# A change to a kernel

A Trainium2 kernel in Tile for eight cores. Each change is traced through the code before it is run; then its result is given, and at the end why.

## The inputs

From the reference program:

~~~python
kernel_name = 'mk_adj_preln_d1_adj_r2_b7f4cd'
_drawn_inputs = setup_float32
def setup_float32(seed: int=0):
    np.random.seed(seed)
    _w = jnp.asarray
    def _rec_inputs():
        import jax
        import jax.numpy as jnp
        _gk = jax.random.key(0)
        x = -0.0005207 + 1.001 * jax.random.normal(jax.random.fold_in(_gk, 1), (4096, 128), jnp.float32)
        _a = jax.random.bernoulli(jax.random.fold_in(_gk, 2), 0.00195312, (4096, 4096))
        _a = jnp.logical_or(_a, jnp.swapaxes(_a, -1, -2))
        _a = jnp.logical_or(_a, jnp.eye(4096, dtype=bool))
        _af = _a.astype(jnp.float32)
        adj = _af
        return (x, adj)
    x, adj = _rec_inputs()
    def _L0_gnn_setup():
        import jax, jax.numpy as jnp
        import numpy as np
        N = 4096
        EMB = 128
        EDGE_P = 0.004
        LN_EPS = 1e-05
        def _layernorm(h, g, b):
            mu = jnp.mean(h, axis=-1, keepdims=True)
            var = jnp.mean(jnp.square(h - mu), axis=-1, keepdims=True)
            return (h - mu) * jax.lax.rsqrt(var + LN_EPS) * g + b
        key = jax.random.key(0)
        ks = jax.random.split(key, 10)
        x = jax.random.normal(ks[0], (N, EMB), dtype=jnp.float32)
        adj = (jax.random.uniform(ks[1], (N, N)) < EDGE_P).astype(jnp.float32)
        adj = jnp.fill_diagonal(adj, 1.0, inplace=False)
        s = 1.0 / np.sqrt(EMB)
        W1 = jax.random.normal(ks[2], (EMB, EMB), dtype=jnp.float32) * s
        b1 = jax.random.normal(ks[3], (EMB,), dtype=jnp.float32) * s
        W2 = jax.random.normal(ks[4], (EMB, EMB), dtype=jnp.float32) * s
        b2 = jax.random.normal(ks[5], (EMB,), dtype=jnp.float32) * s
        W3 = jax.random.normal(ks[6], (EMB, EMB), dtype=jnp.float32) * s
        b3 = jax.random.normal(ks[7], (EMB,), dtype=jnp.float32) * s
        ones = jnp.ones((EMB,), jnp.float32)
        zeros = jnp.zeros((EMB,), jnp.float32)
        return {'x': x, 'adj': adj, 'W1': W1, 'b1': b1, 'W2': W2, 'b2': b2, 'W3': W3, 'b3': b3, 'g1': ones, 'be1': zeros, 'g2': ones, 'be2': zeros, 'g3': ones, 'be3': zeros}
    _L0_gnn_all = _L0_gnn_setup()
    _L0_gnn_in = {k: v for k, v in _L0_gnn_all.items() if k in ('W1', 'b1', 'W2', 'b2', 'W3', 'b3', 'g1', 'be1', 'g2', 'be2', 'g3', 'be3')}
    del _L0_gnn_all
    return {'x': x, 'adj': adj, 'L0_gnn_W1': _L0_gnn_in['W1'], 'L0_gnn_b1': _L0_gnn_in['b1'], 'L0_gnn_W2': _L0_gnn_in['W2'], 'L0_gnn_b2': _L0_gnn_in['b2'], 'L0_gnn_W3': _L0_gnn_in['W3'], 'L0_gnn_b3': _L0_gnn_in['b3'], 'L0_gnn_g1': _L0_gnn_in['g1'], 'L0_gnn_be1': _L0_gnn_in['be1'], 'L0_gnn_g2': _L0_gnn_in['g2'], 'L0_gnn_be2': _L0_gnn_in['be2'], 'L0_gnn_g3': _L0_gnn_in['g3'], 'L0_gnn_be3': _L0_gnn_in['be3']}
def setup_float32(seed=0):
    import zlib
    import numpy as np
    out = dict(_drawn_inputs(seed))
    spreads = {'L0_gnn_g1': (1.0, 0.2),
     'L0_gnn_be1': (0.0, 0.1),
     'L0_gnn_g2': (1.0, 0.2),
     'L0_gnn_be2': (0.0, 0.1),
     'L0_gnn_g3': (1.0, 0.2),
     'L0_gnn_be3': (0.0, 0.1)}
    factors = {}
    for name, (base, spread) in spreads.items():
        noise = np.random.default_rng([zlib.crc32(name.encode()), seed]).standard_normal(out[name].shape)
        drawn = base * np.exp(spread * noise) if base else spread * noise
        out[name] = jnp.asarray(drawn.astype(out[name].dtype))
    for name, factor in factors.items():
        out[name] = (out[name] * factor).astype(out[name].dtype)
    return out
def setup_inputs():
    return {k: jnp.asarray(v).astype(jnp.bfloat16) for k, v in setup_float32(0).items()}
~~~

## The kernel

This version passes the check below.

~~~python
import concourse.bass as bass
import concourse.tile as tile
from concourse import mybir
F32 = mybir.dt.float32
BF16 = mybir.dt.bfloat16
ALU = mybir.AluOpType
ACTF = mybir.ActivationFunctionType
R = 8
NB = 4
E = 128
EPS = 1e-5
GROUPS = [list(range(8))]
BUFS = 7
DEG = {5: 0, 8: 1, 12: 2}
RSUM_DVE = (6, 7, 9, 11, 15)
RSUM_ACT = (12,)
ACT_EVAC = (0, 2, 4, 6, 8, 10, 12, 14)
EARLY = {11: (0, 0), 12: (1, 0), 13: (2, 0)}
ENGINES = {mybir.EngineType.PE, mybir.EngineType.DVE, mybir.EngineType.Activation, mybir.EngineType.Pool,
           mybir.EngineType.SP}
CORES = ("core_a", "core_b", "hbm")
def input_shard_spec():
    return {"x": (CORES, None), "adj": (CORES, None)}
def kernel(tc, ins, outs):
    nc = tc.nc
    P = "L0_gnn_"
    ins = {k: (v[:] if len(v.shape) == 1 else v[:, :]) for k, v in ins.items()}
    out = outs[0][:, :]
    adj_v = ins["adj"].rearrange("(b p) c -> b p c", b=NB)
    x_v = ins["x"].rearrange("(b p) e -> p b e", b=NB)
    with tc.sbuf_pool(name="sb", bufs=1) as sb, \
         tc.sbuf_pool(name="adjp", bufs=BUFS) as adjp, \
         tc.psum_pool(name="pst", bufs=3) as pst, \
         tc.psum_pool(name="psa", bufs=1) as psa, \
         tc.psum_pool(name="psm", bufs=1) as psm:
        def S(shape, dt, name):
            return sb.tile(shape, dt, name=name)
        adj_sb = [None] * 16
        junk = S([128, 1024], BF16, "junk")
        junka = S([128, 1024], BF16, "junka")
        part = S([128, 16], F32, "part")
        x_sb = S([128, NB, E], BF16, "x_sb")
        W = [S([128, E], BF16, f"w{l}") for l in range(3)]
        bb = [S([128, E], BF16, f"bb{l}") for l in range(3)]
        gcol = [S([128, 1], BF16, f"gc{l}") for l in range(2)]
        bcol = [S([128, 1], BF16, f"bc{l}") for l in range(2)]
        grow = [S([128, E], BF16, f"gr{l}") for l in range(3)]
        brow = [S([128, E], BF16, f"br{l}") for l in range(3)]
        def row(name):
            return ins[P + name].unsqueeze(0).to_broadcast([128, E])
        def col(name):
            return ins[P + name].unsqueeze(1)
        recv = [[S([128, R, E], BF16, f"rv{l}_{b}") for b in range(NB)] for l in range(3)]
        fin = [S([64, R, 2, E], BF16, f"fin{b}") for b in range(NB)]
        shared = [t[:] for r_ in recv for t in r_] + [t[:] for t in fin]
        ov = out.rearrange("(r b p q) e -> b p r q e", r=R, b=NB, q=2)
        adjT = [S([128, R * NB, 128], BF16, f"adjT{b}") for b in range(NB)]
        deg4, sqd4, dinv4, epsd4, epsdd4 = [S([128, NB], F32, n) for n in ("deg", "sqd", "dinv", "epsd", "epsdd")]
        deg, sqd, dinv, epsd, epsd2 = [[t[:, b:b + 1] for b in range(NB)] for t in (deg4, sqd4, dinv4, epsd4, epsdd4)]
        res = [None] * NB
        bd = [[None] * NB, [None] * NB]
        bed = [[None] * NB, [None] * NB]
        xo = [None] * NB
        Wf, bf = [None, None], [None, None]
        def lhs(a, r, b):
            return adjT[a][:, NB * r + b, :]
        with tc.collective(replica_groups=GROUPS, shared_outs=shared, sems=17) as cc, \
             tc.manual_schedule(engines=ENGINES):
            def exchange(dst, src, k):
                inc = cc.remote_dma_broadcast_einops(
                    dst, src, remote_sem=cc.sems[k], repeat="R p f -> S p R f")
                cc.wait_inc(cc.sems[k], inc, acquire=[dst])
            wz = S([128, 512], BF16, "wz")
            nc.vector.memset(wz[:], 0.0)
            wp = psa.tile([128, 512], F32, name="wp", tag="acc2")
            def warm_pe(n):
                for _ in range(n):
                    nc.tensor.matmul(wp[:], lhsT=wz[:, :128], rhs=wz[:], start=True, stop=True)
            idb = S([128, 128], BF16, "idb")
            nc.gpsimd.memset(idb[:], 0.0)
            nc.gpsimd.affine_select(out=idb[:], in_=idb[:], compare_op=ALU.not_equal, fill=1.0,
                                    base=0, pattern=[[-1, 128]], channel_multiplier=1)
            b1r = S([128, E], BF16, "b1r")
            nc.gpsimd.memset(b1r[:], 0.0)
            oner = S([128, 128], BF16, "oner")
            nc.gpsimd.memset(oner[:], 1.0)
            ones = S([128, 1], BF16, "ones")
            nc.vector.memset(ones[:], 1.0)
            epsc = S([128, 1], F32, "epsc")
            nc.vector.memset(epsc[:], EPS)
            def load(k):
                adj_sb[k] = adjp.tile([128, 1024], BF16, name="adj", tag="adj")
                nc.sync.dma_start(out=adj_sb[k][:], in_=adj_v[k // 4, :, k % 4 * 1024:(k % 4 + 1) * 1024])
            def late_loads():
                for l in range(2):
                    nc.sync.dma_start(out=W[l + 1][:], in_=ins[P + f"W{l+2}"])
                    nc.sync.dma_start(out=gcol[l][:], in_=col(f"g{l+1}"))
                    nc.sync.dma_start(out=bcol[l][:], in_=col(f"be{l+1}"))
                    nc.sync.dma_start(out=bb[l + 1][:], in_=row(f"b{l+2}"))
                for l in range(3):
                    nc.sync.dma_start(out=grow[l][:], in_=row(f"g{l+1}"))
                    nc.sync.dma_start(out=brow[l][:], in_=row(f"be{l+1}"))
            warm = S([128, 1], F32, "warm")
            nc.scalar.activation(warm[:], epsc[:], ACTF.Sqrt)
            h0 = S([128, NB, E], BF16, "h0")
            h0t = S([128, NB, 128], BF16, "h0t")
            st0 = S([128, NB, 6], F32, "st0")
            mv0 = S([128, NB, 2], F32, "mv0")
            rs0 = S([128, NB], F32, "rs0")
            nm0 = S([128, 1], F32, "nm0")
            def l0_stats():
                for b in range(NB):
                    nc.vector.bn_stats(st0[:, b, :], x_sb[:, b, :])
                for b in range(NB):
                    nc.vector.bn_aggr(mv0[:, b, :], st0[:, b, :])
            def l0_sqrt():
                nc.scalar.activation(rs0[:], mv0[:, :, 1], ACTF.Sqrt, bias=epsc[:])
            def l0_norm():
                nc.vector.reciprocal(rs0[:], rs0[:])
                nc.vector.scalar_tensor_tensor(nm0[:], mv0[:, 3, 0:1], -1.0, rs0[:, 3:4], op0=ALU.mult, op1=ALU.mult)
                for b in range(3):
                    eng = nc.vector if b < 2 else nc.gpsimd
                    eng.tensor_scalar(h0[:, b, :], x_sb[:, b, :], mv0[:, b, 0:1], rs0[:, b:b + 1],
                                      op0=ALU.subtract, op1=ALU.mult)
            def l0_norm3():
                nc.scalar.activation(h0[:, 3, :], x_sb[:, 3, :], ACTF.Identity, bias=nm0[:], scale=rs0[:, 3:4])
            def l0_t():
                pt = psa.tile([128, NB, 128], BF16, name="l0t", tag="acc0")
                for b in range(NB):
                    nc.tensor.transpose(pt[:, b, :], h0[:, b, :], idb[:])
                nc.vector.tensor_scalar(h0t[:], pt[:], 0.0, None, op0=ALU.max)
            h1 = [None] * NB
            def l0_mm():
                pm = psa.tile([128, NB, E], F32, name="l0m", tag="acc3")
                for b in range(NB):
                    nc.tensor.matmul(pm[:, b, :], lhsT=oner[:], rhs=b1r[:], start=True, stop=False)
                    nc.tensor.matmul(pm[:, b, :], lhsT=h0t[:, b, :], rhs=W[0][:], start=False, stop=True)
                    h1[b] = pm[:, b, :]
            cen = S([128, 128], BF16, "cen")
            G, bcb = [None, None], [None, None]
            def fold_prep(l):
                gcf = S([128, 1], F32, f"gcf{l}")
                nc.vector.tensor_copy(gcf[:], gcol[l][:])
                bcb[l] = S([128, 128], BF16, f"bcb{l}")
                nc.vector.tensor_copy(bcb[l][:], bcol[l][:].to_broadcast([128, 128]))
                G[l] = S([128, E], BF16, f"G{l}")
                nc.vector.tensor_scalar(G[l][:], W[l + 1][:], gcf[:], None, op0=ALU.mult)
            def fold(l):
                pm = pst.tile([128, 2, E], F32, name="pmf", tag="u")
                nc.tensor.matmul(pm[:, 0, :], lhsT=cen[:], rhs=G[l][:], start=True, stop=True)
                nc.tensor.matmul(pm[:, 1, :], lhsT=bcb[l][:], rhs=W[l + 1][:], start=True, stop=True)
                Wf[l] = S([128, E], BF16, f"wf{l}")
                nc.scalar.copy(Wf[l][:], pm[:, 0, :])
                bf[l] = S([128, E], F32, f"bf{l}")
                nc.vector.tensor_tensor(bf[l][:], pm[:, 1, :], bb[l + 1][:], op=ALU.add)
            def mk_bd(l, b):
                bd[l][b] = S([128, E], F32, f"bd{l}_{b}")
                nc.gpsimd.tensor_scalar(bd[l][b][:], bf[l][:], dinv[b], None, op0=ALU.mult)
            def mk_bed(l, b):
                bed[l][b] = S([128, E], F32, f"bed{l}_{b}")
                nc.gpsimd.tensor_scalar(bed[l][b][:], brow[l][:], sqd[b], None, op0=ALU.mult)
            def mk_xo(b):
                xo[b] = S([128, E], F32, f"xo{b}")
                nc.gpsimd.tensor_tensor(xo[b][:], x_sb[:, b, :], brow[2][:], op=ALU.add)
            def rsum_dve(k):
                nc.vector.tensor_scalar(junk[:], adj_sb[k][:], 1.0, 0.0, op0=ALU.mult, op1=ALU.add,
                                        accum_out=part[:, k:k + 1])
            def trans(k):
                b, c = divmod(k, 4)
                pt = pst.tile([128, 8, 128], BF16, name="ptr", tag="u")
                for g in range(8):
                    nc.tensor.transpose(pt[:, g, :], adj_sb[k][:, 128 * g:128 * g + 128], idb[:])
                dst = adjT[b][:, 8 * c:8 * c + 8, :]
                if k in ACT_EVAC:
                    nc.scalar.copy(dst, pt[:])
                else:
                    nc.vector.tensor_copy(dst, pt[:])
                if k in (7, 9, 11):
                    rsum_dve(k)
                if k in RSUM_ACT:
                    nc.scalar.activation(junka[:], adj_sb[k][:], ACTF.Copy, accum_out=part[:, k:k + 1])
            pr = psm.tile([128, NB], F32, name="pr")
            on_pe = [k for k in range(16) if k not in RSUM_DVE + RSUM_ACT]
            def rows(k):
                if k not in on_pe:
                    return
                b, c = divmod(k, 4)
                mine = [j for j in on_pe if j // 4 == b]
                for g in range(8 * c, 8 * c + 8):
                    nc.tensor.matmul(pr[:, b:b + 1], lhsT=adjT[b][:, g, :], rhs=ones[:],
                                     start=(k == mine[0] and g == 8 * c), stop=(k == mine[-1] and g == 8 * c + 7))
            def degree(b):
                ks = range(4 * b, 4 * b + 4)
                if all(k in on_pe for k in ks):
                    nc.vector.tensor_copy(deg[b], pr[:, b:b + 1])
                elif not any(k in on_pe for k in ks):
                    nc.vector.tensor_reduce(deg[b], part[:, 4 * b:4 * b + 4], axis=mybir.AxisListType.X, op=ALU.add)
                else:
                    d = [part[:, k:k + 1] for k in ks if k not in on_pe]
                    if len(d) == 1:
                        nc.vector.tensor_tensor(deg[b], pr[:, b:b + 1], d[0], op=ALU.add)
                    else:
                        if len(d) == 3:
                            nc.vector.tensor_tensor(d[0], d[0], d[2], op=ALU.add)
                        nc.vector.scalar_tensor_tensor(deg[b], pr[:, b:b + 1], d[0], d[1], op0=ALU.add, op1=ALU.add)
                nc.scalar.activation(sqd[b], deg[b], ACTF.Sqrt)
            def send0(b):
                nc.vector.reciprocal(dinv[b], sqd[b])
                hs = S([128, E], BF16, f"hs0_{b}")
                nc.vector.tensor_scalar(hs[:], h1[b], dinv[b], None, op0=ALU.mult)
                exchange(recv[0][b][:], hs[:], b)
            def make_layer(l):
                acc = [None] * NB
                def agg(a, b, rs=range(R)):
                    if b == 0 and rs[0] == 0:
                        acc[a] = psa.tile([128, E], F32, name=f"acc{a}", tag=f"acc{a}")
                    for r in rs:
                        nc.tensor.matmul(acc[a][:], lhsT=lhs(a, r, b), rhs=recv[l][b][:, r, :],
                                         start=(b == 0 and r == 0), stop=(b == NB - 1 and r == R - 1))
                return acc, agg
            warm_pe(6)
            nc.gpsimd.tensor_scalar(cen[:], idb[:], 1.0 / E, None, op0=ALU.subtract)
            for k in range(BUFS):
                load(k)
                if k == 1:
                    nc.sync.dma_start(out=x_sb[:], in_=x_v)
                elif k == 4:
                    nc.sync.dma_start(out=W[0][:], in_=ins[P + "W1"])
                    nc.sync.dma_start(out=b1r[0:1, :], in_=ins[P + "b1"].unsqueeze(0))
            l0_stats()
            def mk_res0(b):
                res[b] = S([128, E], F32, f"res0_{b}")
                nc.scalar.mul(res[b][:], h1[b], sqd[b])
            for k in range(16):
                if k == 15:
                    rsum_dve(15)
                trans(k)
                if k == 0:
                    l0_sqrt()
                elif k == 1:
                    l0_norm()
                elif k == 2:
                    l0_norm3()
                if k >= 2:
                    rows(k - 2)
                if k == 4:
                    l0_t()
                elif k == 5:
                    l0_mm()
                if k + BUFS - 2 < 16 and k >= 2:
                    load(k + BUFS - 2)
                if k in DEG:
                    degree(DEG[k])
                if k - 1 in DEG:
                    send0(DEG[k - 1])
                if k == 6:
                    rsum_dve(6)
                if k == 11:
                    acc, agg = make_layer(0)
                if k in EARLY:
                    agg(*EARLY[k])
            late_loads()
            agg(0, 1)
            rows(14)
            degree(3)
            send0(3)
            for b in (3, 0, 1, 2):
                mk_res0(b)
            agg(1, 1)
            agg(2, 1)
            fold_prep(0)
            fold_prep(1)
            agg(0, 2)
            agg(1, 2)
            fold(0)
            fold(1)
            nc.vector.tensor_scalar(epsd4[:], deg4[:], EPS, None, op0=ALU.mult)
            nc.vector.tensor_tensor(epsdd4[:], deg4[:], epsd4[:], op=ALU.mult)
            agg(3, 0)
            def epi_y(l, a, acc):
                y[a] = S([128, E], F32 if l == 2 else BF16, f"y{l}_{a}")
                nc.vector.scalar_tensor_tensor(y[a][:], acc[a][:], 0.0, res[a][:], op0=ALU.max, op1=ALU.add)
            def epi_stats(l, a):
                st = S([128, 6], F32, f"st{l+1}_{a}")
                mv[a] = S([128, 2], F32, f"mv{l+1}_{a}")
                rp[a] = S([128, 1], F32, f"rp{l}_{a}")
                nc.vector.bn_stats(st[:], y[a][:])
                return lambda: nc.vector.bn_aggr(mv[a][:], st[:])
            def epi_t(l, a):
                yt[a] = S([128, 128], BF16, f"yt{l}_{a}")
                pt = pst.tile([128, 128], BF16, name="pt", tag="u")
                nc.tensor.transpose(pt[:], y[a][:], idb[:])
                nc.scalar.copy(yt[a][:], pt[:])
                nc.scalar.activation(rp[a][:], mv[a][:, 1:2], ACTF.Sqrt, bias=epsd2[a], scale=deg[a])
            def epi_rcp(a):
                nc.vector.reciprocal(rp[a][:], rp[a][:])
            def epi_mm(l, a):
                pm = pst.tile([128, E], F32, name="pm", tag="u")
                nc.tensor.matmul(pm[:], lhsT=yt[a][:], rhs=Wf[l][:], start=True, stop=True)
                hs = S([128, E], BF16, f"hs{l+1}_{a}")
                nc.vector.scalar_tensor_tensor(hs[:], pm[:], rp[a][:], bd[l][a][:], op0=ALU.mult, op1=ALU.add)
                exchange(recv[l + 1][a][:], hs[:], (l + 1) * NB + a)
            def epi_res(l, a):
                ds = S([128, 1], F32, f"ds{l}_{a}")
                nc.vector.tensor_scalar(ds[:], deg[a], rp[a][:], None, op0=ALU.mult)
                nm = S([128, 1], F32, f"nm{l}_{a}")
                nc.vector.tensor_scalar(nm[:], mv[a][:, 0:1], ds[:], -1.0, op0=ALU.mult, op1=ALU.mult)
                u = S([128, E], F32, f"u{l}_{a}")
                nc.scalar.activation(u[:], y[a][:], ACTF.Identity, bias=nm[:], scale=ds[:])
                t = S([128, E], F32, f"t{l}_{a}")
                nc.gpsimd.tensor_tensor(t[:], u[:], grow[l][:], op=ALU.mult)
                res[a] = S([128, E], F32, f"res{l+1}_{a}")
                nc.gpsimd.tensor_tensor(res[a][:], t[:], bed[l][a][:], op=ALU.add)
            def out_sqrt(a):
                nc.scalar.activation(rp[a][:], mv[a][:, 1:2], ACTF.Sqrt, bias=epsd[a])
            t2 = [S([128, E], F32, f"t2_{a}") for a in range(NB)]
            def out_t(a):
                nc.vector.scalar_tensor_tensor(t2[a][:], y[a][:], mv[a][:, 0:1], grow[2][:],
                                               op0=ALU.subtract, op1=ALU.mult)
            def out_o(a):
                o = S([128, E], BF16, f"o_{a}")
                nc.vector.scalar_tensor_tensor(o[:], t2[a][:], rp[a][:], xo[a][:], op0=ALU.mult, op1=ALU.add)
                n = 2 if a == NB - 1 else 1
                w = 64 // n
                for h in range(n):
                    k = 3 * NB + a + h
                    dst = fin[a][w * h:w * h + w, :, :, :]
                    inc = 0
                    for q in range(2):
                        inc += cc.remote_dma_broadcast_einops(
                            dst[:, :, q, :], o[2 * w * h + q:2 * w * (h + 1):2, :],
                            remote_sem=cc.sems[k], repeat="R p f -> S p R f")
                    cc.wait_inc(cc.sems[k], inc, acquire=[dst])
                    nc.sync.dma_start(out=ov[a, w * h:w * h + w], in_=dst)
            y, mv, rp, yt = [None] * NB, [None] * NB, [None] * NB, [None] * NB
            EXTRA = {1: (3, 1), 2: (2, 2), 3: (3, 2)}
            for l in range(2):
                if l:
                    acc, agg = make_layer(l)
                    for b in (0, 1):
                        for a in range(NB):
                            agg(a, b)
                            if b == 0:
                                if a == 0:
                                    epi_t(0, NB - 1)
                                elif a == 1:
                                    epi_rcp(NB - 1)
                                    epi_mm(0, NB - 1)
                            if b == 1:
                                epi_res(l - 1, a)
                if l == 0:
                    for b in range(NB):
                        mk_bd(0, b)
                for b in range(NB):
                    mk_bed(l, b)
                for a in range(NB):
                    if l:
                        agg(a, 2)
                    elif a:
                        agg(*EXTRA[a])
                    if a:
                        epi_t(l, a - 1)
                    agg(a, 3)
                    epi_y(l, a, acc)
                    if a:
                        epi_rcp(a - 1)
                    aggr = epi_stats(l, a)
                    if a:
                        epi_mm(l, a - 1)
                    aggr()
                for b in range(NB):
                    if l == 0:
                        mk_bd(1, b)
                    else:
                        mk_xo(b)
            acc, agg = make_layer(2)
            agg(0, 0)
            epi_t(1, NB - 1)
            agg(1, 0)
            epi_rcp(NB - 1)
            epi_mm(1, NB - 1)
            for a in range(NB):
                epi_res(1, a)
            agg(0, 1)
            agg(1, 1)
            agg(2, 0, range(3))
            agg(0, 2)
            agg(1, 2)
            agg(0, 3)
            epi_y(2, 0, acc)
            g0 = epi_stats(2, 0)
            agg(1, 3)
            g0()
            out_sqrt(0)
            epi_y(2, 1, acc)
            out_t(0)
            epi_rcp(0)
            g1 = epi_stats(2, 1)
            out_o(0)
            g1()
            out_sqrt(1)
            out_t(1)
            epi_rcp(1)
            out_o(1)
            for a in (2, 3):
                for b in range(NB):
                    agg(a, b, range(3 if a == 2 and b == 0 else 0, R))
                epi_y(2, a, acc)
                epi_stats(2, a)()
                out_sqrt(a)
                out_t(a)
                epi_rcp(a)
                out_o(a)
~~~

## The check

Each version is built for the chip and then run in the instruction-level simulator with its race detector on. The run must end, and the outputs must be finite and agree with the reference within bounds. A version can fail by a data race, a semaphore race, a deadlock, NaN or inf, wrong values, a read of memory that it has not written, or a refusal by the build. The simulator fills memory that was never written with NaN and refuses most reads of bytes that still belong to an earlier tile. Tile gives a tile its slot at its first write; tiles of one tag take their slots in the order in which the code first writes them, while other ready work may be reordered; a deadlock over slots is found when the kernel is built.

## Change 1, to the kernel above

~~~diff
--- before.py
+++ after.py
@@ -10,12 +10,10 @@
 E = 128
 EPS = 1e-5
 GROUPS = [list(range(8))]
-BUFS = 7
-DEG = {5: 0, 8: 1, 12: 2}
-RSUM_DVE = (6, 7, 9, 11, 15)
-RSUM_ACT = (12,)
+RSUM_DVE = (7, 10, 11, 15)
+RSUM_ACT = (6, 14)
 ACT_EVAC = (0, 2, 4, 6, 8, 10, 12, 14)
-EARLY = {11: (0, 0), 12: (1, 0), 13: (2, 0)}
+EARLY = {8: ((0, 0),), 9: ((1, 0),), 10: ((0, 1),), 11: ((1, 1),), 12: ((2, 0),), 13: ((2, 1),)}
 ENGINES = {mybir.EngineType.PE, mybir.EngineType.DVE, mybir.EngineType.Activation, mybir.EngineType.Pool,
            mybir.EngineType.SP}
 CORES = ("core_a", "core_b", "hbm")
@@ -29,7 +27,7 @@
     adj_v = ins["adj"].rearrange("(b p) c -> b p c", b=NB)
     x_v = ins["x"].rearrange("(b p) e -> p b e", b=NB)
     with tc.sbuf_pool(name="sb", bufs=1) as sb, \
-         tc.sbuf_pool(name="adjp", bufs=BUFS) as adjp, \
+         tc.sbuf_pool(name="adjp", bufs=16) as adjp, \
          tc.psum_pool(name="pst", bufs=3) as pst, \
          tc.psum_pool(name="psa", bufs=1) as psa, \
          tc.psum_pool(name="psm", bufs=1) as psm:
@@ -76,21 +74,28 @@
             def warm_pe(n):
                 for _ in range(n):
                     nc.tensor.matmul(wp[:], lhsT=wz[:, :128], rhs=wz[:], start=True, stop=True)
+            b1r = S([128, E], BF16, "b1r")
+            nc.gpsimd.memset(b1r[:], 0.0)
             idb = S([128, 128], BF16, "idb")
             nc.gpsimd.memset(idb[:], 0.0)
             nc.gpsimd.affine_select(out=idb[:], in_=idb[:], compare_op=ALU.not_equal, fill=1.0,
                                     base=0, pattern=[[-1, 128]], channel_multiplier=1)
-            b1r = S([128, E], BF16, "b1r")
-            nc.gpsimd.memset(b1r[:], 0.0)
             oner = S([128, 128], BF16, "oner")
             nc.gpsimd.memset(oner[:], 1.0)
             ones = S([128, 1], BF16, "ones")
             nc.vector.memset(ones[:], 1.0)
+            mhalf = S([128, 1], F32, "mhalf")
+            nc.vector.memset(mhalf[:], -0.5)
             epsc = S([128, 1], F32, "epsc")
             nc.vector.memset(epsc[:], EPS)
+            loads = [None] * 16
             def load(k):
                 adj_sb[k] = adjp.tile([128, 1024], BF16, name="adj", tag="adj")
-                nc.sync.dma_start(out=adj_sb[k][:], in_=adj_v[k // 4, :, k % 4 * 1024:(k % 4 + 1) * 1024])
+                loads[k] = nc.sync.dma_start(out=adj_sb[k][:], in_=adj_v[k // 4, :, k % 4 * 1024:(k % 4 + 1) * 1024])
+                if 5 <= k <= 14:
+                    tc.add_manual_dep(loads[k].ins, loads[k - 4].ins.name,
+                                      mybir.DependencyInfo(mybir.DependencyClass.Sync, mybir.DependencyReason.DATA),
+                                      reason="short load queue")
             def late_loads():
                 for l in range(2):
                     nc.sync.dma_start(out=W[l + 1][:], in_=ins[P + f"W{l+2}"])
@@ -100,6 +105,9 @@
                 for l in range(3):
                     nc.sync.dma_start(out=grow[l][:], in_=row(f"g{l+1}"))
                     nc.sync.dma_start(out=brow[l][:], in_=row(f"be{l+1}"))
+            nc.sync.dma_start(out=x_sb[:], in_=x_v)
+            nc.scalar.dma_start(out=W[0][:], in_=ins[P + "W1"])
+            nc.scalar.dma_start(out=b1r[0:1, :], in_=ins[P + "b1"].unsqueeze(0))
             warm = S([128, 1], F32, "warm")
             nc.scalar.activation(warm[:], epsc[:], ACTF.Sqrt)
             h0 = S([128, NB, E], BF16, "h0")
@@ -113,16 +121,13 @@
                     nc.vector.bn_stats(st0[:, b, :], x_sb[:, b, :])
                 for b in range(NB):
                     nc.vector.bn_aggr(mv0[:, b, :], st0[:, b, :])
-            def l0_sqrt():
+            def l0_norm():
                 nc.scalar.activation(rs0[:], mv0[:, :, 1], ACTF.Sqrt, bias=epsc[:])
-            def l0_norm():
                 nc.vector.reciprocal(rs0[:], rs0[:])
                 nc.vector.scalar_tensor_tensor(nm0[:], mv0[:, 3, 0:1], -1.0, rs0[:, 3:4], op0=ALU.mult, op1=ALU.mult)
                 for b in range(3):
-                    eng = nc.vector if b < 2 else nc.gpsimd
-                    eng.tensor_scalar(h0[:, b, :], x_sb[:, b, :], mv0[:, b, 0:1], rs0[:, b:b + 1],
-                                      op0=ALU.subtract, op1=ALU.mult)
-            def l0_norm3():
+                    nc.vector.tensor_scalar(h0[:, b, :], x_sb[:, b, :], mv0[:, b, 0:1], rs0[:, b:b + 1],
+                                            op0=ALU.subtract, op1=ALU.mult)
                 nc.scalar.activation(h0[:, 3, :], x_sb[:, 3, :], ACTF.Identity, bias=nm0[:], scale=rs0[:, 3:4])
             def l0_t():
                 pt = psa.tile([128, NB, 128], BF16, name="l0t", tag="acc0")
@@ -171,14 +176,14 @@
                 for g in range(8):
                     nc.tensor.transpose(pt[:, g, :], adj_sb[k][:, 128 * g:128 * g + 128], idb[:])
                 dst = adjT[b][:, 8 * c:8 * c + 8, :]
+                if k in RSUM_ACT:
+                    nc.scalar.activation(junka[:], adj_sb[k][:], ACTF.Copy, accum_out=part[:, k:k + 1])
                 if k in ACT_EVAC:
                     nc.scalar.copy(dst, pt[:])
+                elif k < 15:
+                    nc.vector.tensor_copy(dst, pt[:])
                 else:
-                    nc.vector.tensor_copy(dst, pt[:])
-                if k in (7, 9, 11):
-                    rsum_dve(k)
-                if k in RSUM_ACT:
-                    nc.scalar.activation(junka[:], adj_sb[k][:], ACTF.Copy, accum_out=part[:, k:k + 1])
+                    return lambda: nc.vector.tensor_copy(dst, pt[:])
             pr = psm.tile([128, NB], F32, name="pr")
             on_pe = [k for k in range(16) if k not in RSUM_DVE + RSUM_ACT]
             def rows(k):
@@ -189,23 +194,13 @@
                 for g in range(8 * c, 8 * c + 8):
                     nc.tensor.matmul(pr[:, b:b + 1], lhsT=adjT[b][:, g, :], rhs=ones[:],
                                      start=(k == mine[0] and g == 8 * c), stop=(k == mine[-1] and g == 8 * c + 7))
-            def degree(b):
-                ks = range(4 * b, 4 * b + 4)
-                if all(k in on_pe for k in ks):
+            def send0(b):
+                d = [part[:, k:k + 1] for k in range(4 * b, 4 * b + 4) if k not in on_pe]
+                if d:
+                    nc.vector.scalar_tensor_tensor(deg[b], pr[:, b:b + 1], d[0], d[1], op0=ALU.add, op1=ALU.add)
+                else:
                     nc.vector.tensor_copy(deg[b], pr[:, b:b + 1])
-                elif not any(k in on_pe for k in ks):
-                    nc.vector.tensor_reduce(deg[b], part[:, 4 * b:4 * b + 4], axis=mybir.AxisListType.X, op=ALU.add)
-                else:
-                    d = [part[:, k:k + 1] for k in ks if k not in on_pe]
-                    if len(d) == 1:
-                        nc.vector.tensor_tensor(deg[b], pr[:, b:b + 1], d[0], op=ALU.add)
-                    else:
-                        if len(d) == 3:
-                            nc.vector.tensor_tensor(d[0], d[0], d[2], op=ALU.add)
-                        nc.vector.scalar_tensor_tensor(deg[b], pr[:, b:b + 1], d[0], d[1], op0=ALU.add, op1=ALU.add)
-                nc.scalar.activation(sqd[b], deg[b], ACTF.Sqrt)
-            def send0(b):
-                nc.vector.reciprocal(dinv[b], sqd[b])
+                nc.gpsimd.tensor_tensor(dinv[b], deg[b], mhalf[:], op=ALU.pow)
                 hs = S([128, E], BF16, f"hs0_{b}")
                 nc.vector.tensor_scalar(hs[:], h1[b], dinv[b], None, op0=ALU.mult)
                 exchange(recv[0][b][:], hs[:], b)
@@ -218,60 +213,61 @@
                         nc.tensor.matmul(acc[a][:], lhsT=lhs(a, r, b), rhs=recv[l][b][:, r, :],
                                          start=(b == 0 and r == 0), stop=(b == NB - 1 and r == R - 1))
                 return acc, agg
-            warm_pe(6)
+            warm_pe(7)
             nc.gpsimd.tensor_scalar(cen[:], idb[:], 1.0 / E, None, op0=ALU.subtract)
-            for k in range(BUFS):
+            for k in range(16):
                 load(k)
+            late_loads()
+            l0_stats()
+            l0_norm()
+            acc, agg = make_layer(0)
+            def early(k):
+                for u in EARLY.get(k, ()):
+                    agg(*u)
+            for k in range(16):
+                if k == 11:
+                    rsum_dve(k)
+                if k == 15:
+                    rows(13)
+                    rsum_dve(15)
+                evac15 = trans(k)
+                if k == 10:
+                    rsum_dve(10)
                 if k == 1:
-                    nc.sync.dma_start(out=x_sb[:], in_=x_v)
+                    l0_t()
+                elif k == 2:
+                    rows(0)
+                elif k == 3:
+                    rows(1)
+                    l0_mm()
                 elif k == 4:
-                    nc.sync.dma_start(out=W[0][:], in_=ins[P + "W1"])
-                    nc.sync.dma_start(out=b1r[0:1, :], in_=ins[P + "b1"].unsqueeze(0))
-            l0_stats()
-            def mk_res0(b):
+                    rows(2)
+                    rows(3)
+                    send0(0)
+                elif k == 6:
+                    rows(4)
+                    rows(5)
+                    rsum_dve(7)
+                    send0(1)
+                elif k == 10:
+                    rows(8)
+                    rows(9)
+                elif k == 11:
+                    send0(2)
+                elif k == 14:
+                    rows(12)
+                early(k)
+            send0(3)
+            evac15()
+            nc.scalar.activation(sqd4[:], deg4[:], ACTF.Sqrt)
+            for b in (3, 0, 1, 2):
                 res[b] = S([128, E], F32, f"res0_{b}")
                 nc.scalar.mul(res[b][:], h1[b], sqd[b])
-            for k in range(16):
-                if k == 15:
-                    rsum_dve(15)
-                trans(k)
-                if k == 0:
-                    l0_sqrt()
-                elif k == 1:
-                    l0_norm()
-                elif k == 2:
-                    l0_norm3()
-                if k >= 2:
-                    rows(k - 2)
-                if k == 4:
-                    l0_t()
-                elif k == 5:
-                    l0_mm()
-                if k + BUFS - 2 < 16 and k >= 2:
-                    load(k + BUFS - 2)
-                if k in DEG:
-                    degree(DEG[k])
-                if k - 1 in DEG:
-                    send0(DEG[k - 1])
-                if k == 6:
-                    rsum_dve(6)
-                if k == 11:
-                    acc, agg = make_layer(0)
-                if k in EARLY:
-                    agg(*EARLY[k])
-            late_loads()
-            agg(0, 1)
-            rows(14)
-            degree(3)
-            send0(3)
-            for b in (3, 0, 1, 2):
-                mk_res0(b)
-            agg(1, 1)
-            agg(2, 1)
+            agg(0, 2)
+            agg(1, 2)
+            agg(2, 2)
             fold_prep(0)
             fold_prep(1)
-            agg(0, 2)
-            agg(1, 2)
             fold(0)
             fold(1)
             nc.vector.tensor_scalar(epsd4[:], deg4[:], EPS, None, op0=ALU.mult)
@@ -333,7 +329,7 @@
                     cc.wait_inc(cc.sems[k], inc, acquire=[dst])
                     nc.sync.dma_start(out=ov[a, w * h:w * h + w], in_=dst)
             y, mv, rp, yt = [None] * NB, [None] * NB, [None] * NB, [None] * NB
-            EXTRA = {1: (3, 1), 2: (2, 2), 3: (3, 2)}
+            EXTRA = {1: (3, 1), 2: (3, 2)}
             for l in range(2):
                 if l:
                     acc, agg = make_layer(l)
@@ -356,7 +352,7 @@
                 for a in range(NB):
                     if l:
                         agg(a, 2)
-                    elif a:
+                    elif a in EXTRA:
                         agg(*EXTRA[a])
                     if a:
                         epi_t(l, a - 1)
~~~

### Trace

1. The diff in order.
 - Constants: `BUFS` and `DEG` go; the DVE row sums are 7, 10, 11, 15; the ACT ones are 6, 14; `EARLY` holds six aggregates.
 - Pool `adjp` grows to 16 slots of `[128,1024]` BF16.
 - `b1r` is cleared before `idb`; new `mhalf` `[128,1]` F32.
 - `load` keeps its DMA handles and adds edges for k = 5..14.
 - `x_sb` moves to the head of the SP queue; `W[0]` and `b1r` row 0 go to the ACT queue.
 - Layer-0 norm is merged and leaves Pool; `trans` puts the ACT sum first and defers evacuation 15.
 - `degree` goes; `send0` forms `deg` and takes `dinv` by a Pool `pow`.
 - All loads, the late ones included, precede the main loop, which is re-timed.
 - One Sqrt writes `sqd4`; `agg(2,2)` leaves `EXTRA` for the code before the folds.

2. Space. The adjacency pool takes 16 x 2048 = 32 KiB per partition, 18 KiB more than before. With `adjT` (32 KiB), `recv` (24 KiB) and `fin` (16 KiB), the large tiles total 104 KiB, and the rest are tiles of 256 to 2048 bytes. PSUM tags are unchanged: three `u` slots, `acc0..3` and `pr`, eight banks. Space closes far below the roughly 208 KiB usable.

3. Do the load edges point backwards? The call gives `loads[k].ins` first and `loads[k - 4].ins.name` second. The language describes `issue_after` as adding an edge to the earlier instruction from each later one, so "from" is the dependent. Load 5 waits for load 1, load 9 for 5, load 14 for 10; load 15 has no edge. Every target is already issued on SP, and with 16 slots no load waits for a consumer. No cycle forms.

4. Initial writers. `b1r` is memset on all 128 rows by Pool, then row 0 is written by `nc.scalar.dma_start`. That overlap is a tracked write-after-write, so the DMA waits for Pool. The ACT queue may issue plain DMAs (the DMA page of the Trainium skill names SP and ACT as hardware-descriptor issuers). `W[0]` and `b1r` are first read in `l0_mm` at k=3. `x_sb` is loaded before `l0_stats`. `mhalf` is written by DVE before any `send0`.

5. Layer 0. `l0_norm` writes `rs0`, its reciprocal, `nm0`, then `h0` 0..2 on DVE and 3 on ACT. `l0_t` at k=1 uses `acc0`; its sole reader writes `h0t`. `l0_mm` at k=3 uses `acc3` for `h1`: 4 x 128 x 4 = 2048 bytes, one bank. Each column's pair of matmuls finishes before the next `start=True`, so cleared bits hurt no open group.

6. Are row sums complete? `on_pe` is 0,1,2,3,4,5,8,9,12,13. Calls: 0 at k=2, 1 at 3, 2 and 3 at 4, 4 and 5 at 6, 8 and 9 at 10, 12 at 14, 13 at 15 before `trans(15)`. Each follows its chunk's evacuation in the program. Column 0 starts at k=0 and stops at 3; column 1 uses 4 and 5; column 2 uses 8 and 9; column 3 uses 12 and 13. Groups are sequential in the `pr` bank, so a start clears bits only of finished groups and leaves their data, as the PSUM page of the Trainium skill states.

7. The partial sums: block 1 needs 6 (ACT, in `trans(6)`) and 7 (`rsum_dve(7)` at k=6, before its transpose but after its load). Block 2 needs 10 and 11, both before `send0(2)` at k=11. Block 3 needs 14 (ACT) and 15 (DVE), before `send0(3)`. Thus `d` has length zero or two and `d[1]` exists. The combining operation has one PSUM tensor input, `pr`.

8. Is `nc.gpsimd.tensor_tensor(dinv[b], deg[b], mhalf[:], op=ALU.pow)` legal and finite? All three operands are F32 SBUF columns, so Pool does not touch PSUM. The inputs put ones on the diagonal, so degree is at least one and power -0.5 is the old reciprocal square root. The Trainium skill does not say whether Pool's elementwise form accepts `pow`; this leaves build risk, with no printed refusal. DVE to Pool to DVE dependencies are tracked.

9. Does an early aggregate read unfinished memory? `agg(a,b)` reads groups `4*r+b` up to 31, hence all four chunks of block a. At k=8 and 10, a=0 needs chunks 0..3; at 9 and 11, a=1 needs 4..7; at 12 and 13, a=2 needs 8..11. All were evacuated earlier. Receive buffers 0 and 1 are sent at k=4 and k=6 with `wait_inc(..., acquire=[dst])` before these reads.

10. Accumulation counts: acc 0 gets b=0,1,2 and then 3; acc 1 the same. Acc 2 gets 0,1, then the new `agg(2, 2)`, then 3. Acc 3 gets 0 before the layer loop, 1 at a=1, 2 at a=2, 3 last. `EXTRA` no longer has key 3 and `elif a in EXTRA` protects it. Nothing is omitted or doubled.

11. Can PSUM tags deadlock? `acc0` at k=8 follows `l0t`'s read at k=1. `acc2` at k=12 replaces unread `wp`. `acc3` opens in `agg(3,0)`, after four residual reads of `h1`; those need `sqd4` from all degrees, and no degree needs acc 3. For tag `u`, `trans(15)` takes the slot of 12, which ACT evacuates; fold 0 follows 13 and fold 1 follows 14. Chunk 15 waits for DVE through `send0(3)`, which needs PE rows 12 and 13, already before its transposes, and Pool's power. No edge returns to `evac15`.

12. The lambda returned at k=15 keeps that trip's `pt` and `dst`; it runs before `agg(3,0)`, the first reader of `adjT[3]` chunk 15. Earlier overwrites of `evac15` are only `None`.

13. Removed square roots: old `sqd[b]` readers are `mk_res0` and `mk_bed`; both now follow `nc.scalar.activation(sqd4[:], deg4[:], ACTF.Sqrt)`. `dinv` readers follow their sends.

14. Cross-core traffic: semaphores 0..3 still receive one broadcast and one wait each per core, into `recv` tiles with no other writer. All cores order the sends 0,1,2,3, and each send precedes its own wait, so a blocked Pool or PE cannot withhold the send it waits for.

15. Forecast: the riskiest new access is acc 2's early read at k=12, closed by evacuations 8..11 and the acquires of receives 0 and 1. The remaining doubts are the build's acceptance of Pool `pow` and the manual edge form. A pass is expected.

Verdict before the run: it passes the check (chance of passing: 84 in 100).

### Result

The version passed the check.

## Why change 1 passed

A near version read memory that it had not written, or went out of bounds:

~~~text
concourse.bass_interp.WorkerFailure: Worker process crashed during simulation: 1 (exit code 1), 2 (exit code 1), 4 (exit code 1), 5 (exit code 1), 6 (exit code 1), 7 (exit code 1), 8 (exit code 1)
Worker 1 raised RuntimeError: Attempt to read data for sbuf tensor adjT2_147 (id: 43) accessed memory that's uninitialized
(The other workers' errors are in this exception's `raised`, and on stderr.)
~~~

From that version to this one:

~~~diff
--- before.py
+++ after.py
@@ -14,5 +14,5 @@
 RSUM_ACT = (6, 14)
 ACT_EVAC = (0, 2, 4, 6, 8, 10, 12, 14)
-EARLY = {8: ((0, 0), (1, 0)), 9: ((2, 0),), 11: ((0, 1),), 12: ((1, 1),), 13: ((2, 1),)}
+EARLY = {8: ((0, 0),), 9: ((1, 0),), 10: ((0, 1),), 11: ((1, 1),), 12: ((2, 0),), 13: ((2, 1),)}
 ENGINES = {mybir.EngineType.PE, mybir.EngineType.DVE, mybir.EngineType.Activation, mybir.EngineType.Pool,
            mybir.EngineType.SP}
~~~

The place most likely to break is the first early aggregate of block 2, the read of `adjT[2]` while the main loop is still filling it. In `agg(a, b)` the operand is `lhs(a, r, b)`, that is `adjT[a][:, NB * r + b, :]`. With r from 0 to 7 it touches groups b to 28 + b, so all four chunks of block a. `adjT[2]` is filled by `trans(8)` to `trans(11)`, eight groups each, and `early(k)` runs after `trans(k)` in each trip. In this version the first block 2 entry is `12: ((2, 0),)`, after `trans(11)`, so every group has been written.

The near version had `9: ((2, 0),)`. At k=9 only chunks 8 and 9 exist, groups 0 to 15, while r=4 reads group 16. Its message names that buffer: `adjT2_147` "accessed memory that's uninitialized". A read placed in the code before its write gets no dependency on it, so no wait could help. The deciding rule is the message's: a plain matmul's read of unwritten bytes is refused.

The other entries keep the same bound: block 0 is complete after k=3 and block 1 after k=7, before their first uses at 8 and 9.

The trace in hindsight. The forecast was right, and step 9 decided it: it requires chunks 8 to 11 for a=2 and finds them written before k=12.

Three steps have false words. Step 2 says that the remaining tiles are of 256 to 2048 bytes; `epsc`, `mhalf`, `part`, `deg4` and others hold from 4 to 64 bytes per partition, which does not change the conclusion on space. Step 13 names only `mk_res0` and `mk_bed` as old readers of `sqd[b]`; the removed `nc.vector.reciprocal(dinv[b], sqd[b])` in `send0` was a third, and the Pool `pow` replaces it. Step 14 says "each send precedes its own wait, so a blocked Pool or PE cannot withhold the send". `cc.wait_inc` by default executes nothing and holds no engine; later accesses of the acquired `recv` tile wait for the count. So Pool is never blocked there, while PE can wait at the `agg` matmuls; each core's send of a block stands before its first read of that block, so the conclusion holds.

Step 3 took the direction of `add_manual_dep` from a description of `issue_after`, an inference. Step 8 left Pool `pow` open. The pass shows that the build accepts both the edges and `pow`, and that the values agree in the simulator; on the chip, not run.

To carry over. When a change moves a consumer earlier inside a loop that fills a buffer piece by piece, list every index the consumer reads, strides included, and check that the trip writing the highest piece comes first in the code.
